# A change to a kernel

A Trainium2 kernel in Tile for eight cores. Each change is traced through the code before it is run; then its result is given, and at the end why.

## The inputs

From the reference program:

~~~python
kernel_name = 'mk_seq_postln_d1_jaxref_r4_5cb9ad'
_drawn_inputs = setup_float32
def setup_float32(seed: int=0):
    np.random.seed(seed)
    _w = jnp.asarray
    def _L0_attn_setup():
        import jax, jax.numpy as jnp
        import numpy as np
        B, S, E, H = (2, 512, 256, 16)
        D = E // H
        key = jax.random.key(0)
        ks = jax.random.split(key, 8)
        hidden_states = jax.random.normal(ks[0], (B, S, E), dtype=jnp.float32)
        Wq = jax.random.normal(ks[1], (E, E), dtype=jnp.float32) * 0.02
        Wk = jax.random.normal(ks[2], (E, E), dtype=jnp.float32) * 0.02
        Wv = jax.random.normal(ks[3], (E, E), dtype=jnp.float32) * 0.02
        bq = jnp.zeros((E,), jnp.float32)
        bk = jnp.zeros((E,), jnp.float32)
        bv = jnp.zeros((E,), jnp.float32)
        eye = jnp.eye(E, dtype=jnp.float32)
        Wfq = eye + jax.random.normal(ks[4], (E, E), dtype=jnp.float32) * 0.02
        Wfk = eye + jax.random.normal(ks[5], (E, E), dtype=jnp.float32) * 0.02
        bfq = jnp.zeros((E,), jnp.float32)
        bfk = jnp.zeros((E,), jnp.float32)
        return dict(hidden_states=hidden_states, Wq=Wq, bq=bq, Wk=Wk, bk=bk, Wv=Wv, bv=bv, Wfq=Wfq, bfq=bfq, Wfk=Wfk, bfk=bfk)
    _L0_attn_in = _L0_attn_setup()
    def _L0_ffn_setup():
        import jax, jax.numpy as jnp
        import numpy as np
        B, S, D, T = (4, 1024, 256, 8)
        key = jax.random.key(0)
        k1, k2, k3, k4 = jax.random.split(key, 4)
        x = jax.random.normal(k1, (B, S, D), dtype=jnp.float32)
        tile_sigs = jax.random.normal(k2, (T, D), dtype=jnp.float32)
        bound = 1.0 / np.sqrt(D)
        W = jax.random.uniform(k3, (T, D, D), minval=-bound, maxval=bound, dtype=jnp.float32)
        b = jax.random.uniform(k4, (T, D), minval=-bound, maxval=bound, dtype=jnp.float32)
        return {'x': x, 'tile_sigs': tile_sigs, 'W': W, 'b': b}
    _L0_ffn_in = _L0_ffn_setup()
    _d = {'L0_attn_hidden_states': _L0_attn_in['hidden_states'], 'L0_attn_Wq': _L0_attn_in['Wq'], 'L0_attn_bq': _L0_attn_in['bq'], 'L0_attn_Wk': _L0_attn_in['Wk'], 'L0_attn_bk': _L0_attn_in['bk'], 'L0_attn_Wv': _L0_attn_in['Wv'], 'L0_attn_bv': _L0_attn_in['bv'], 'L0_attn_Wfq': _L0_attn_in['Wfq'], 'L0_attn_bfq': _L0_attn_in['bfq'], 'L0_attn_Wfk': _L0_attn_in['Wfk'], 'L0_attn_bfk': _L0_attn_in['bfk'], 'L0_ffn_tile_sigs': _L0_ffn_in['tile_sigs'], 'L0_ffn_W': _L0_ffn_in['W'], 'L0_ffn_b': _L0_ffn_in['b']}
    _x0 = _d['L0_attn_hidden_states']
    _d['L0_attn_hidden_states'] = jax.random.normal(jax.random.fold_in(jax.random.key(0), 1), (4, 1024, 256), dtype=_x0.dtype)
    del _x0
    return _d
def setup_float32(seed=0):
    import zlib
    import numpy as np
    out = dict(_drawn_inputs(seed))
    spreads = {'L0_attn_bq': (0.0, 0.8),
     'L0_attn_bk': (0.0, 0.723),
     'L0_attn_bv': (0.0, 0.1),
     'L0_attn_bfq': (0.0, 0.414),
     'L0_attn_bfk': (0.0, 0.8)}
    factors = {'L0_attn_Wq': 3.13, 'L0_attn_Wfq': 3.15}
    for name, (base, spread) in spreads.items():
        noise = np.random.default_rng([zlib.crc32(name.encode()), seed]).standard_normal(out[name].shape)
        drawn = base * np.exp(spread * noise) if base else spread * noise
        out[name] = jnp.asarray(drawn.astype(out[name].dtype))
    for name, factor in factors.items():
        out[name] = (out[name] * factor).astype(out[name].dtype)
    return out
def setup_inputs():
    return {k: jnp.asarray(v).astype(jnp.bfloat16) for k, v in setup_float32(0).items()}
~~~

## The kernel

This version passes the check below.

~~~python
from contextlib import ExitStack
import concourse.bass as bass
from concourse import mybir
from concourse.libnrt import PhysicalAddress, logical_to_physical_core_id
from concourse.replica_groups import get_dma_mask_from_physical
ACT = mybir.ActivationFunctionType
ALU = mybir.AluOpType
AX = mybir.AxisListType
ET = mybir.EngineType
F32 = mybir.dt.float32
BF = mybir.dt.bfloat16
U32 = mybir.dt.uint32
EPS = 1e-5
PSUM = bass.MemoryType.PSUM
GROUPS = [list(range(8))]
def input_shard_spec():
    return {"L0_attn_hidden_states": (("core_a", "core_b"), "hbm", None)}
def kernel(tc, ins, outs):
    nc = tc.nc
    x_d = ins["L0_attn_hidden_states"]
    out_d = outs[0]
    pe, dve, act, pool = nc.tensor, nc.vector, nc.scalar, nc.gpsimd
    with (
        tc.tile_pool(name="const", bufs=1) as cp,
        tc.tile_pool(name="small", bufs=4) as sp,
        tc.tile_pool(name="xmp", bufs=4) as xp,
        tc.tile_pool(name="ps", bufs=8, space=PSUM) as ps,
        ExitStack() as es,
    ):
        def bank(shape, dt=F32):
            return ps.tile(shape, dt, name="b")
        wfk = cp.tile([128, 2, 256], BF, name="wfk")
        wk = cp.tile([128, 2, 256], BF, name="wk")
        x = cp.tile([128, 4, 256], BF, name="x")
        wv = cp.tile([128, 2, 256], BF, name="wv")
        wfq = cp.tile([128, 2, 256], BF, name="wfq")
        wq = cp.tile([128, 2, 256], BF, name="wq")
        wx = cp.tile([128, 8, 2, 256], BF, name="wx")
        bcol = cp.tile([128, 2, 2], BF, name="bcol")
        brow = cp.tile([128, 512], BF, name="brow")
        bvcol = cp.tile([128, 2], BF, name="bvcol")
        sig = cp.tile([8, 256], BF, name="sig")
        bx = cp.tile([128, 256], BF, name="bx")
        every = cp.tile([128, 4, 8, 256], BF, name="every")
        kvx = cp.tile([128, 2, 136], BF, name="kvx")
        ident = cp.tile([128, 128], BF, name="ident")
        ones = cp.tile([128, 512], BF, name="ones")
        dve.memset(ones[:], 1.0)
        dve.memset(brow[:], 0.0)
        dve.memset(bx[:], 0.0)
        rm = lambda n: ins[n][:, :].rearrange("(o p) m -> p o m", p=128)
        cm = lambda n: ins[n][:, :].rearrange("(p c) e -> p c e", c=2)
        xv = x_d[:, :, :].flatten().rearrange("(p j f) -> p j f", p=128, j=4)
        with tc.manual_schedule(engines={ET.Pool, ET.SP}):
            pool.memset(ident[:], 0.0)
            pool.affine_select(out=ident[:], in_=ident[:], compare_op=ALU.not_equal, fill=1.0, base=0, pattern=[[-1, 128]], channel_multiplier=1)
            nc.scalar.preload_act_table_set("natural_log_exp_and_others")
            nc.sync.dma_start(out=wfk[:], in_=rm("L0_attn_Wfk"))
            nc.scalar.dma_start(out=wk[:], in_=cm("L0_attn_Wk"))
            nc.sync.dma_start(out=x[:], in_=xv)
            nc.scalar.dma_start(out=wv[:], in_=rm("L0_attn_Wv"))
            nc.sync.dma_start(out=bcol[:, :, 0], in_=ins["L0_attn_bk"][:].rearrange("(p c) -> p c", c=2))
            nc.sync.dma_start(out=wfq[:], in_=rm("L0_attn_Wfq"))
            nc.sync.dma_start(out=wq[:], in_=cm("L0_attn_Wq"))
            pool.dma_start(out=brow[0:1, 0:256], in_=ins["L0_attn_bfk"][:].unsqueeze(0))
            pool.dma_start(out=bcol[:, :, 1], in_=ins["L0_attn_bq"][:].rearrange("(p c) -> p c", c=2))
            pool.dma_start(out=brow[0:1, 256:512], in_=ins["L0_attn_bfq"][:].unsqueeze(0))
            pool.dma_start(out=sig[:], in_=ins["L0_ffn_tile_sigs"][:, :])
            pool.dma_start(out=bvcol[:], in_=ins["L0_attn_bv"][:].rearrange("(c p) -> p c", p=128))
            pool.dma_start(out=bx[0:8, :], in_=ins["L0_ffn_b"][:, :])
            for h in range(4):
                nc.sync.dma_start(
                    out=wx[:, 2 * h : 2 * h + 2], in_=ins["L0_ffn_W"][2 * h : 2 * h + 2, :, :].rearrange("t (c p) e -> p t c e", p=128)
                )
        cc = es.enter_context(tc.collective(replica_groups=GROUPS, shared_outs=[kvx[:], every[:]], sems=5))
        bm = cp.tile([128, 136], BF, name="bm")
        pool.memset(bm[:], 1.0)
        bmv = bm[:, 0:128].rearrange("p (h d) -> p h d", d=16)
        bm8 = bm[:, 128:136]
        pool.affine_select(out=bm8, in_=bm8, compare_op=ALU.is_ge, fill=0.0, base=0, pattern=[[-16, 8]], channel_multiplier=1)
        pool.affine_select(out=bm8, in_=bm8, compare_op=ALU.is_ge, fill=0.0, base=15, pattern=[[16, 8]], channel_multiplier=-1)
        pool.affine_select(out=bmv, in_=bmv, compare_op=ALU.is_ge, fill=0.0, base=0, pattern=[[-16, 8], [0, 16]], channel_multiplier=1)
        pool.affine_select(out=bmv, in_=bmv, compare_op=ALU.is_ge, fill=0.0, base=15, pattern=[[16, 8], [0, 16]], channel_multiplier=-1)
        pidx = cp.tile([128, 1], F32, name="pidx")
        pool.iota(pidx[:], pattern=[[0, 1]], base=0, channel_multiplier=1, allow_small_or_imprecise_dtypes=True)
        inv128 = cp.tile([128, 128], BF, name="inv128")
        inv256 = cp.tile([128, 128], BF, name="inv256")
        epst = cp.tile([128, 1], F32, name="epst")
        cen0 = cp.tile([128, 128], BF, name="cen0")
        cen1 = cp.tile([128, 128], BF, name="cen1")
        xT = cp.tile([128, 2, 512], BF, name="xT")
        wfkT = cp.tile([128, 2, 256], BF, name="wfkT")
        wfqT = cp.tile([128, 2, 256], BF, name="wfqT")
        rhsk = cp.tile([128, 2, 512], BF, name="rhsk")
        rhsq = cp.tile([128, 2, 256], BF, name="rhsq")
        biask = cp.tile([128, 256], BF, name="biask")
        bvc = cp.tile([128, 2], BF, name="bvc")
        biasq = cp.tile([128, 256], BF, name="biasq")
        ek = cp.tile([128, 4, 256], BF, name="ek")
        va = cp.tile([128, 4, 2, 129], BF, name="va")
        kvo = cp.tile([128, 2, 136], BF, name="kvo")
        eq = cp.tile([128, 4, 256], BF, name="eq")
        qT = cp.tile([128, 2, 512], BF, name="qT")
        sgn = cp.tile([8, 256], BF, name="sgn")
        sgnT = cp.tile([128, 2, 8], BF, name="sgnT")
        sgnc = cp.tile([128, 2, 8], BF, name="sgnc")
        attn = cp.tile([128, 4, 256], BF, name="attn")
        attnT = cp.tile([128, 2, 512], BF, name="attnT")
        xcT = cp.tile([128, 2, 512], BF, name="xcT")
        sq = cp.tile([128, 2, 512], BF, name="sq")
        idxB = cp.tile([128, 512], BF, name="idxB")
        stdB = cp.tile([128, 512], F32, name="stdB")
        oh = cp.tile([128, 512], BF, name="oh")
        z = cp.tile([128, 4, 256], BF, name="z")
        HS = [slice(0, 256), slice(256, 512)]
        cen = [cen0, cen1]
        def js(j):
            return slice(j * 128, (j + 1) * 128)
        def filler(n, cols=512):
            for _ in range(n):
                pe.matmul(junk[:, 0:cols], ones[:, 0:128], ones[:, 0:cols], start=True, stop=True)
        def wT(src, strided, split):
            p = [bank([128, 256], BF) for _ in range(2)] if split else bank([128, 2, 256], BF)
            for c in range(2):
                for o in range(2):
                    blk = src[:, o, bass.DynSlice(c, 128, 2)] if strided else src[:, o, js(c)]
                    pe.transpose(p[c][:, js(o)] if split else p[:, c, js(o)], blk, ident[:])
            return p
        def product(w, wfT, split):
            p = [bank([128, 256]) for _ in range(2)] if split else bank([128, 2, 256])
            for i in range(2):
                for c in range(2):
                    pe.matmul(p[i][:] if split else p[:, i, :], w[:, c, js(i)], wfT[:, c, :], start=c == 0, stop=c == 1)
            return p
        def bias_mm(row, col, wfT):
            p = bank([128, 256])
            pe.matmul(p[:], ones[:, 0:128], row, start=True, stop=False)
            for c in range(2):
                pe.matmul(p[:], bcol[:, c, col : col + 1].to_broadcast([128, 128]), wfT[:, c, :], start=False, stop=c == 1)
            return p
        pk, nmk, zk, rz = [None] * 4, [None] * 4, [None] * 4, [None] * 4
        pv_ = [None] * 2
        def k_mm(j):
            pk[j] = bank([128, 256])
            for c in range(2):
                pe.matmul(pk[j][:], xT[:, c, js(j)], rhsk[:, c, 0:256], start=c == 0, stop=False)
            pe.matmul(pk[j][:], inv128[:], biask[:], start=False, stop=True)
        def v_mm(h):
            pv_[h] = bank([128, 2, 256])
            for jj in range(2):
                for c in range(2):
                    pe.matmul(pv_[h][:, jj, :], xT[:, c, js(2 * h + jj)], rhsk[:, c, 256:512], start=c == 0, stop=c == 1)
        def k_max(j):
            nmk[j] = sp.tile([128, 1], F32, name="nm")
            dve.tensor_reduce(nmk[j][:], pk[j][:], AX.X, ALU.max, negate=True)
        def k_exp(j):
            zk[j] = sp.tile([128, 1], F32, name="zk")
            act.activation(ek[:, j, :], pk[j][:], ACT.Exp, bias=nmk[j][:], accum_out=zk[j][:])
        def k_rz(j):
            rz[j] = sp.tile([128, 1], F32, name="rz")
            dve.reciprocal(rz[j][:], zk[j][:])
            pool.tensor_copy(va[:, j, :, 128], rz[j][:].to_broadcast([128, 2]))
        def v_scale(j, eng):
            src = pv_[j // 2][:, j % 2].rearrange("p (g d) -> p g d", g=2)
            if eng == "v":
                dve.tensor_scalar(va[:, j, :, 0:128], src, rz[j][:], None, ALU.mult)
            else:
                act.activation(va[:, j, :, 0:128], src, ACT.Copy, scale=rz[j][:])
        def kv_mm(kv, j):
            for g in range(2):
                pe.matmul(kv[:, g, 0:129], ek[:, j, js(g)], va[:, j, g, :], start=j == 0 and g == 0, stop=j == 3 and g == 1)
        pq, nmq = [None] * 4, [None] * 4
        def q_mm(j):
            pq[j] = bank([128, 256])
            for c in range(2):
                pe.matmul(pq[j][:], xT[:, c, js(j)], rhsq[:, c, :], start=c == 0, stop=False)
            pe.matmul(pq[j][:], inv128[:], biasq[:], start=False, stop=True)
        def q_max(j):
            nmq[j] = sp.tile([128, 1], F32, name="nm")
            dve.tensor_reduce(nmq[j][:], pq[j][:], AX.X, ALU.max, negate=True)
        def q_exp(j):
            act.activation(eq[:, j, :], pq[j][:], ACT.Exp, bias=nmq[j][:])
        def q_T(h):
            p = bank([128, 2, 256], BF)
            for jj in range(2):
                for g in range(2):
                    pe.transpose(p[:, g, js(jj)], eq[:, 2 * h + jj, js(g)], ident[:])
            return p
        def q_evac(h, p):
            dve.tensor_copy(qT[:, :, HS[h]], p[:])
        cx, xc, sc = [None] * 4, [None] * 2, [None] * 2
        def ctx(j, src):
            if src is kvo:
                cx[j] = bank([128, 2, 136])
            for g in range(2):
                pe.matmul(cx[j][:, g, :], qT[:, g, js(j)], src[:, g, :], start=src is kvo and g == 0, stop=src is kvx and g == 1)
        def xc_x(h):
            xc[h] = bank([128, 2, 256])
            for c in range(2):
                for i in range(2):
                    pe.matmul(xc[h][:, c, :], cen[c ^ i][:], xT[:, i, HS[h]], start=i == 0 and c == 0, stop=False)
                pe.matmul(xc[h][:, c, :], ident[:], bvc[:, c : c + 1].to_broadcast([128, 256]), start=False, stop=False)
        def scores_x(h):
            sc[h] = bank([128, 2, 10])
            for jj in range(2):
                for c in range(2):
                    pe.matmul(sc[h][:, jj, 0:8], xT[:, c, js(2 * h + jj)], sgnc[:, c, :], start=c == 0 and jj == 0, stop=False)
                    pe.matmul(sc[h][:, jj, 0:8], bvcol[:, c : c + 1].to_broadcast([128, 128]), sgnc[:, c, :], start=False, stop=False)
        def attn_out(h):
            rd = sp.tile([128, 2, 2, 8], F32, name="rd")
            for jj in range(2):
                dve.reciprocal(rd[:, jj], cx[2 * h + jj][:, :, 128:136])
            for jj in range(2):
                dve.tensor_tensor(
                    attn[:, 2 * h + jj, :].rearrange("p (g h d) -> p g h d", g=2, d=16),
                    cx[2 * h + jj][:, :, 0:128].rearrange("p g (h d) -> p g h d", d=16),
                    rd[:, jj].unsqueeze(3).to_broadcast([128, 2, 8, 16]),
                    ALU.mult,
                )
        def attn_T(h):
            p = bank([128, 2, 256], BF)
            for jj in range(2):
                for c in range(2):
                    pe.transpose(p[:, c, js(jj)], attn[:, 2 * h + jj, js(c)], ident[:])
            act.copy(attnT[:, :, HS[h]], p[:])
        def scores_attn(h):
            for jj in range(2):
                for c in range(2):
                    pe.matmul(sc[h][:, jj, 0:8], attnT[:, c, js(2 * h + jj)], sgnc[:, c, :], start=False, stop=c == 1 and jj == 1)
        def xc_attn(h):
            for c in range(2):
                for i in range(2):
                    pe.matmul(xc[h][:, c, :], cen[c ^ i][:], attnT[:, i, HS[h]], start=False, stop=i == 1 and c == 1)
        def xc_out(h):
            act.copy(xcT[:, :, HS[h]], xc[h][:])
        def route(h):
            mi = sp.tile([128, 2, 8], U32, name="mi")
            mx = sp.tile([128, 2, 8], F32, name="mx")
            for jj in range(2):
                dve.max(mx[:, jj], sc[h][:, jj, 0:8])
            for jj in range(2):
                dve.max_index(mi[:, jj, :], mx[:, jj], sc[h][:, jj, 0:8])
            di = sp.tile([128, 2, 128], BF, name="di")
            dve.tensor_tensor(di[:], ident[:].unsqueeze(1).to_broadcast([128, 2, 128]), mi[:, :, 0:1].to_broadcast([128, 2, 128]), ALU.mult)
            return di
        def route_out(h, di):
            pi = bank([128, 256])
            pe.matmul(pi[:], ones[:, 0:128], di[:], start=True, stop=True)
            act.copy(idxB[:, HS[h]], pi[:])
        def std(h):
            act.activation(sq[:, :, HS[h]], xc[h][:], ACT.Square)
            pv = bank([128, 256])
            for c in range(2):
                pe.matmul(pv[:], inv256[:], sq[:, c, HS[h]], start=c == 0, stop=c == 1)
            for jj in range(2):
                for c in range(2):
                    pe.matmul(sc[h][:, jj, 8:9], sq[:, c, js(2 * h + jj)], inv256[:, 0:1], start=c == 0, stop=c == 1)
            return pv
        def std_out(h, pv):
            lv = sp.tile([128, 256], F32, name="lvB")
            act.activation(lv[:], pv[:], ACT.Ln, bias=epst[:])
            act.activation(stdB[:, HS[h]], lv[:], ACT.Exp, scale=0.5)
        def onehot(h):
            dve.scalar_tensor_tensor(oh[:, HS[h]], idxB[:, HS[h]], pidx[:], stdB[:, HS[h]], ALU.is_equal, ALU.mult)
            e2 = sp.tile([128, 2], F32, name="e2")
            dve.tensor_scalar(e2[:], sc[h][:, :, 8], EPS, EPS, ALU.add, ALU.mult)
            return e2
        mks = {}
        def mask(h, t):
            if t < 8:
                mks[h, t] = xp.tile([128, 256], BF, name="mk")
                dve.tensor_scalar(mks[h, t][:], idxB[:, HS[h]], float(t), None, ALU.is_equal)
        def masked(h, t):
            xm = xp.tile([128, 2, 256], BF, name="xm")
            dve.tensor_tensor(xm[:], xcT[:, :, HS[h]], mks[h, t][:].unsqueeze(1).to_broadcast([128, 2, 256]), ALU.mult)
            return xm
        def ffn_begin(h):
            pz = [bank([128, 256]) for _ in range(2)]
            for jj in range(2):
                for c in range(2):
                    pe.matmul(pz[jj][:, js(c)], xcT[:, c, js(2 * h + jj)], ident[:], start=c == 0, stop=False)
            return pz
        def ffn_expert(pz, t, xm):
            for jj in range(2):
                for c in range(2):
                    pe.matmul(pz[jj][:], xm[:, c, js(jj)], wx[:, t, c, :], start=False, stop=False)
        def ffn_end(h, pz):
            for jj in range(2):
                pe.matmul(pz[jj][:], oh[:, js(2 * h + jj)], bx[:], start=False, stop=True)
        def ln2(h, pz, e2, eng):
            mv = sp.tile([128, 2, 2], F32, name="mv2")
            rs = sp.tile([128, 2], F32, name="rs2")
            st = sp.tile([128, 2, 6], F32, name="st2")
            for jj in range(2):
                dve.bn_stats(st[:, jj], pz[jj][:])
            for jj in range(2):
                dve.bn_aggr(mv[:, jj], st[:, jj])
            lv = sp.tile([128, 2], F32, name="lv")
            for jj in range(2):
                act.activation(lv[:, jj : jj + 1], mv[:, jj, 1:2], ACT.Ln, bias=e2[:, jj : jj + 1])
            act.activation(rs[:], lv[:], ACT.Exp, scale=-0.5)
            nmr = sp.tile([128, 2], F32, name="nmr")
            if eng == "v":
                dve.scalar_tensor_tensor(nmr[:, 0:1], mv[:, 0, 0:1], -1.0, rs[:, 0:1], ALU.mult, ALU.mult)
                act.activation(z[:, 2 * h], pz[0][:], ACT.Identity, scale=rs[:, 0:1], bias=nmr[:, 0:1])
                dve.tensor_scalar(z[:, 2 * h + 1], pz[1][:], mv[:, 1, 0:1], rs[:, 1:2], ALU.subtract, ALU.mult)
            else:
                dve.scalar_tensor_tensor(nmr[:], mv[:, :, 0], -1.0, rs[:], ALU.mult, ALU.mult)
                for jj in range(2):
                    act.activation(z[:, 2 * h + jj], pz[jj][:], ACT.Identity, scale=rs[:, jj : jj + 1], bias=nmr[:, jj : jj + 1])
        out_v = out_d[:, :, :].flatten().rearrange("(r p j f) -> j p r f", r=8, p=128, j=4)
        def emit(j):
            inc = cc.remote_dma_broadcast_einops(every[:, j], z[:, j, :], remote_sem=cc.sems[j], repeat="R p f -> S p R f")
            cc.wait_inc(cc.sems[j], inc, acquire=[every[:, j]])
            nc.sync.dma_start(out=out_v[j], in_=every[:, j])
        with tc.manual_schedule(engines={ET.PE, ET.DVE, ET.Activation}):
            dve.memset(inv128[:], 1.0 / 128)
            dve.memset(inv256[:], 1.0 / 256)
            dve.memset(cen1[:], -1.0 / 256)
            dve.memset(epst[:], EPS)
            dve.tensor_tensor(cen0[:], ident[:], cen1[:], ALU.add)
            junk = bank([128, 512])
            filler(4)
            p = wT(wfk, True, True)
            dve.tensor_copy(wfkT[:, 0], p[0][:])
            act.copy(wfkT[:, 1], p[1][:])
            filler(1)
            p = product(wk, wfkT, True)
            dve.tensor_copy(rhsk[:, 0, 0:256], p[0][:])
            act.copy(rhsk[:, 1, 0:256], p[1][:])
            pt = bank([128, 2, 512], BF)
            for j in range(4):
                for c in range(2):
                    pe.transpose(pt[:, c, js(j)], x[:, j, js(c)], ident[:])
            dve.tensor_copy(xT[:, :, 0:256], pt[:, :, 0:256])
            pb = bias_mm(brow[:, 0:256], 0, wfkT)
            p = wT(wv, False, False)
            act.copy(biask[:], pb[:])
            dve.tensor_copy(xT[:, :, 256:512], pt[:, :, 256:512])
            act.copy(rhsk[:, :, 256:512], p[:])
            k_mm(0)
            k_mm(1)
            p = wT(wfq, True, False)
            k_max(0)
            dve.tensor_copy(wfqT[:], p[:])
            k_exp(0)
            k_mm(2)
            k_mm(3)
            k_max(1)
            k_exp(1)
            v_mm(0)
            k_max(2)
            v_mm(1)
            pqw = product(wq, wfqT, False)
            k_exp(2)
            k_rz(0)
            pqb = bias_mm(brow[:, 256:512], 1, wfqT)
            k_max(3)
            k_exp(3)
            k_rz(1)
            v_scale(1, "v")
            v_scale(0, "s")
            kv = bank([128, 2, 136])
            kv_mm(kv, 0)
            kv_mm(kv, 1)
            act.copy(rhsq[:], pqw[:])
            k_rz(2)
            v_scale(2, "v")
            act.copy(biasq[:], pqb[:])
            k_rz(3)
            v_scale(3, "v")
            kv_mm(kv, 2)
            kv_mm(kv, 3)
            q_mm(0)
            q_mm(1)
            dve.tensor_tensor(kvo[:, :, 0:128], kv[:, :, 0:128], bm[:, 0:128].unsqueeze(1).to_broadcast([128, 2, 128]), ALU.mult)
            dve.tensor_tensor(kvo[:, :, 128:136], bm[:, 128:136].unsqueeze(1).to_broadcast([128, 2, 8]), kv[:, :, 128:129].to_broadcast([128, 2, 8]), ALU.mult)
            s_kv = cc.sems[4]
            for arm in tc.SwitchCoreId([ET.Pool], n=128):
                me = arm.logical % 8
                peer = logical_to_physical_core_id(arm.logical - me + (me ^ 1), arm.node_id_4)
                pa = PhysicalAddress.from_phys(peer, node_id=arm.node_id_4)
                mask_ = get_dma_mask_from_physical(arm.pa.phys, peer)
                cc.remote_dma(kvx[:], kvo[:], remote_sem=s_kv, pid=pa.pnc, routing_id=pa.rid, dma_engine_mask=mask_)
            cc.wait_inc(s_kv, 16, acquire=[kvx[:]])
            act.sign(sgn[:], sig[:])
            q_max(0)
            q_exp(0)
            q_max(1)
            q_exp(1)
            q_mm(2)
            q_mm(3)
            q_max(2)
            q_exp(2)
            pg = bank([128, 2, 8], BF)
            for c in range(2):
                pe.transpose(pg[:, c, :], sgn[:, js(c)], ident[0:8, 0:8])
            dve.tensor_copy(sgnT[:], pg[:])
            pt0 = q_T(0)
            q_evac(0, pt0)
            q_max(3)
            q_exp(3)
            pg = bank([128, 2, 9])
            for c in range(2):
                for i in range(2):
                    pe.matmul(pg[:, c, 0:8], cen[c ^ i][:], sgnT[:, i, :], start=i == 0, stop=i == 1)
                for i in range(2):
                    pe.matmul(pg[:, c, 8:9], cen[c ^ i][:], bvcol[:, i : i + 1], start=i == 0, stop=i == 1)
            dve.tensor_copy(sgnc[:], pg[:, :, 0:8])
            dve.tensor_copy(bvc[:], pg[:, :, 8])
            ctx(0, kvo)
            ctx(1, kvo)
            ctx(0, kvx)
            ctx(1, kvx)
            attn_out(0)
            scores_x(0)
            xc_x(0)
            pt1 = q_T(1)
            q_evac(1, pt1)
            attn_T(0)
            scores_attn(0)
            xc_attn(0)
            di0 = route(0)
            xc_out(0)
            for j in (2, 3):
                ctx(j, kvo)
                ctx(j, kvx)
            route_out(0, di0)
            attn_out(1)
            xc_x(1)
            scores_x(1)
            attn_T(1)
            scores_attn(1)
            xc_attn(1)
            pz0 = ffn_begin(0)
            mask(0, 0)
            mask(0, 1)
            for t in range(8):
                xm = masked(0, t)
                mask(0, t + 2)
                ffn_expert(pz0, t, xm)
                if t == 0:
                    pv0 = std(0)
                    std_out(0, pv0)
                    di1 = route(1)
                if t == 1:
                    xc_out(1)
                    route_out(1, di1)
                if t == 3:
                    pv1 = std(1)
                    std_out(1, pv1)
                    e20 = onehot(0)
            ffn_end(0, pz0)
            pz1 = ffn_begin(1)
            mask(1, 0)
            mask(1, 1)
            for t in range(8):
                xm = masked(1, t)
                mask(1, t + 2)
                ffn_expert(pz1, t, xm)
                if t == 1:
                    ln2(0, pz0, e20, "s")
                if t == 4:
                    e21 = onehot(1)
            ffn_end(1, pz1)
            ln2(1, pz1, e21, "v")
            for j in range(4):
                emit(j)
~~~

## The check

Each version is built for the chip and then run in the instruction-level simulator with its race detector on. The run must end, and the outputs must be finite and agree with the reference within bounds. A version can fail by a data race, a semaphore race, a deadlock, NaN or inf, wrong values, a read of memory that it has not written, or a refusal by the build. The simulator fills memory that was never written with NaN and refuses most reads of bytes that still belong to an earlier tile. Tile gives a tile its slot at its first write; tiles of one tag take their slots in the order in which the code first writes them, while other ready work may be reordered; a deadlock over slots is found when the kernel is built.

## Change 1, to the kernel above

~~~diff
--- before.py
+++ after.py
@@ -41,7 +41,7 @@
         bvcol = cp.tile([128, 2], BF, name="bvcol")
         sig = cp.tile([8, 256], BF, name="sig")
         bx = cp.tile([128, 256], BF, name="bx")
-        every = cp.tile([128, 4, 8, 256], BF, name="every")
+        every = cp.tile([128, 8, 4, 256], BF, name="every")
         kvx = cp.tile([128, 2, 136], BF, name="kvx")
         ident = cp.tile([128, 128], BF, name="ident")
         ones = cp.tile([128, 512], BF, name="ones")
@@ -56,10 +56,11 @@
             pool.affine_select(out=ident[:], in_=ident[:], compare_op=ALU.not_equal, fill=1.0, base=0, pattern=[[-1, 128]], channel_multiplier=1)
             nc.scalar.preload_act_table_set("natural_log_exp_and_others")
             nc.sync.dma_start(out=wfk[:], in_=rm("L0_attn_Wfk"))
-            nc.scalar.dma_start(out=wk[:], in_=cm("L0_attn_Wk"))
-            nc.sync.dma_start(out=x[:], in_=xv)
-            nc.scalar.dma_start(out=wv[:], in_=rm("L0_attn_Wv"))
-            nc.sync.dma_start(out=bcol[:, :, 0], in_=ins["L0_attn_bk"][:].rearrange("(p c) -> p c", c=2))
+            nc.scalar.dma_start(out=x[:, 0:2], in_=xv[:, 0:2])
+            nc.sync.dma_start(out=wk[:], in_=cm("L0_attn_Wk"))
+            nc.scalar.dma_start(out=bcol[:, :, 0], in_=ins["L0_attn_bk"][:].rearrange("(p c) -> p c", c=2))
+            nc.sync.dma_start(out=wv[:], in_=rm("L0_attn_Wv"))
+            nc.scalar.dma_start(out=x[:, 2:4], in_=xv[:, 2:4])
             nc.sync.dma_start(out=wfq[:], in_=rm("L0_attn_Wfq"))
             nc.sync.dma_start(out=wq[:], in_=cm("L0_attn_Wq"))
             pool.dma_start(out=brow[0:1, 0:256], in_=ins["L0_attn_bfk"][:].unsqueeze(0))
@@ -81,8 +82,10 @@
         pool.affine_select(out=bm8, in_=bm8, compare_op=ALU.is_ge, fill=0.0, base=15, pattern=[[16, 8]], channel_multiplier=-1)
         pool.affine_select(out=bmv, in_=bmv, compare_op=ALU.is_ge, fill=0.0, base=0, pattern=[[-16, 8], [0, 16]], channel_multiplier=1)
         pool.affine_select(out=bmv, in_=bmv, compare_op=ALU.is_ge, fill=0.0, base=15, pattern=[[16, 8], [0, 16]], channel_multiplier=-1)
-        pidx = cp.tile([128, 1], F32, name="pidx")
-        pool.iota(pidx[:], pattern=[[0, 1]], base=0, channel_multiplier=1, allow_small_or_imprecise_dtypes=True)
+        iota8 = cp.tile([128, 8], F32, name="iota8")
+        pool.iota(iota8[:], pattern=[[1, 8]], base=0, channel_multiplier=0, allow_small_or_imprecise_dtypes=True)
+        ohp = cp.tile([128, 4, 128], BF, name="ohp")
+        pool.memset(ohp[:], 0.0)
         inv128 = cp.tile([128, 128], BF, name="inv128")
         inv256 = cp.tile([128, 128], BF, name="inv256")
         epst = cp.tile([128, 1], F32, name="epst")
@@ -109,7 +112,6 @@
         xcT = cp.tile([128, 2, 512], BF, name="xcT")
         sq = cp.tile([128, 2, 512], BF, name="sq")
         idxB = cp.tile([128, 512], BF, name="idxB")
-        stdB = cp.tile([128, 512], F32, name="stdB")
         oh = cp.tile([128, 512], BF, name="oh")
         z = cp.tile([128, 4, 256], BF, name="z")
         HS = [slice(0, 256), slice(256, 512)]
@@ -140,6 +142,13 @@
             return p
         pk, nmk, zk, rz = [None] * 4, [None] * 4, [None] * 4, [None] * 4
         pv_ = [None] * 2
+        def k_mm_direct(j):
+            pk[j] = bank([128, 256])
+            pe.matmul(pk[j][:], ones[:, 0:128], brow[:, 0:256], start=True, stop=False)
+            for c in range(2):
+                pe.matmul(pk[j][:], bcol[:, c, 0:1].to_broadcast([128, 128]), wfkT[:, c, :], start=False, stop=False)
+            for c in range(2):
+                pe.matmul(pk[j][:], xT[:, c, js(j)], rhsk[:, c, 0:256], start=False, stop=c == 1)
         def k_mm(j):
             pk[j] = bank([128, 256])
             for c in range(2):
@@ -199,7 +208,6 @@
             for c in range(2):
                 for i in range(2):
                     pe.matmul(xc[h][:, c, :], cen[c ^ i][:], xT[:, i, HS[h]], start=i == 0 and c == 0, stop=False)
-                pe.matmul(xc[h][:, c, :], ident[:], bvc[:, c : c + 1].to_broadcast([128, 256]), start=False, stop=False)
         def scores_x(h):
             sc[h] = bank([128, 2, 10])
             for jj in range(2):
@@ -229,12 +237,14 @@
                     pe.matmul(sc[h][:, jj, 0:8], attnT[:, c, js(2 * h + jj)], sgnc[:, c, :], start=False, stop=c == 1 and jj == 1)
         def xc_attn(h):
             for c in range(2):
+                pe.matmul(xc[h][:, c, :], ident[:], bvc[:, c : c + 1].to_broadcast([128, 256]), start=False, stop=False)
                 for i in range(2):
                     pe.matmul(xc[h][:, c, :], cen[c ^ i][:], attnT[:, i, HS[h]], start=False, stop=i == 1 and c == 1)
         def xc_out(h):
             act.copy(xcT[:, :, HS[h]], xc[h][:])
+        mis, stds, e2s, oh8s = [None] * 2, [None] * 2, [None] * 2, [None] * 2
         def route(h):
-            mi = sp.tile([128, 2, 8], U32, name="mi")
+            mi = mis[h] = sp.tile([128, 2, 8], U32, name="mi")
             mx = sp.tile([128, 2, 8], F32, name="mx")
             for jj in range(2):
                 dve.max(mx[:, jj], sc[h][:, jj, 0:8])
@@ -249,22 +259,25 @@
             act.copy(idxB[:, HS[h]], pi[:])
         def std(h):
             act.activation(sq[:, :, HS[h]], xc[h][:], ACT.Square)
-            pv = bank([128, 256])
-            for c in range(2):
-                pe.matmul(pv[:], inv256[:], sq[:, c, HS[h]], start=c == 0, stop=c == 1)
             for jj in range(2):
                 for c in range(2):
                     pe.matmul(sc[h][:, jj, 8:9], sq[:, c, js(2 * h + jj)], inv256[:, 0:1], start=c == 0, stop=c == 1)
-            return pv
-        def std_out(h, pv):
-            lv = sp.tile([128, 256], F32, name="lvB")
-            act.activation(lv[:], pv[:], ACT.Ln, bias=epst[:])
-            act.activation(stdB[:, HS[h]], lv[:], ACT.Exp, scale=0.5)
+        def std_out(h):
+            lv = sp.tile([128, 2], F32, name="lvB")
+            act.activation(lv[:], sc[h][:, :, 8], ACT.Ln, bias=epst[:])
+            stds[h] = sp.tile([128, 2], F32, name="std")
+            act.activation(stds[h][:], lv[:], ACT.Exp, scale=0.5)
+        def onehot_eq(h):
+            oh8s[h] = sp.tile([128, 2, 8], F32, name="oh8")
+            dve.tensor_tensor(oh8s[h][:], iota8[:].unsqueeze(1).to_broadcast([128, 2, 8]), mis[h][:, :, 0:1].to_broadcast([128, 2, 8]), ALU.is_equal)
         def onehot(h):
-            dve.scalar_tensor_tensor(oh[:, HS[h]], idxB[:, HS[h]], pidx[:], stdB[:, HS[h]], ALU.is_equal, ALU.mult)
-            e2 = sp.tile([128, 2], F32, name="e2")
-            dve.tensor_scalar(e2[:], sc[h][:, :, 8], EPS, EPS, ALU.add, ALU.mult)
-            return e2
+            e2s[h] = sp.tile([128, 2], F32, name="e2")
+            dve.tensor_scalar(e2s[h][:], sc[h][:, :, 8], EPS, EPS, ALU.add, ALU.mult)
+            dve.tensor_tensor(ohp[:, 2 * h : 2 * h + 2, 0:8], oh8s[h][:], stds[h][:].unsqueeze(2).to_broadcast([128, 2, 8]), ALU.mult)
+            p = bank([128, 2, 128], BF)
+            for jj in range(2):
+                pe.transpose(p[:, jj, :], ohp[:, 2 * h + jj, :], ident[:])
+            act.copy(oh[:, HS[h]], p[:])
         mks = {}
         def mask(h, t):
             if t < 8:
@@ -274,45 +287,38 @@
             xm = xp.tile([128, 2, 256], BF, name="xm")
             dve.tensor_tensor(xm[:], xcT[:, :, HS[h]], mks[h, t][:].unsqueeze(1).to_broadcast([128, 2, 256]), ALU.mult)
             return xm
-        def ffn_begin(h):
-            pz = [bank([128, 256]) for _ in range(2)]
-            for jj in range(2):
-                for c in range(2):
-                    pe.matmul(pz[jj][:, js(c)], xcT[:, c, js(2 * h + jj)], ident[:], start=c == 0, stop=False)
-            return pz
-        def ffn_expert(pz, t, xm):
-            for jj in range(2):
-                for c in range(2):
-                    pe.matmul(pz[jj][:], xm[:, c, js(jj)], wx[:, t, c, :], start=False, stop=False)
-        def ffn_end(h, pz):
-            for jj in range(2):
-                pe.matmul(pz[jj][:], oh[:, js(2 * h + jj)], bx[:], start=False, stop=True)
-        def ln2(h, pz, e2, eng):
-            mv = sp.tile([128, 2, 2], F32, name="mv2")
-            rs = sp.tile([128, 2], F32, name="rs2")
-            st = sp.tile([128, 2, 6], F32, name="st2")
-            for jj in range(2):
-                dve.bn_stats(st[:, jj], pz[jj][:])
-            for jj in range(2):
-                dve.bn_aggr(mv[:, jj], st[:, jj])
-            lv = sp.tile([128, 2], F32, name="lv")
-            for jj in range(2):
-                act.activation(lv[:, jj : jj + 1], mv[:, jj, 1:2], ACT.Ln, bias=e2[:, jj : jj + 1])
-            act.activation(rs[:], lv[:], ACT.Exp, scale=-0.5)
-            nmr = sp.tile([128, 2], F32, name="nmr")
+        def masked1(j, t):
+            xm = xp.tile([128, 2, 128], BF, name="xm1")
+            dve.tensor_tensor(xm[:], xcT[:, :, js(j)], mks[j // 2, t][:, js(j % 2)].unsqueeze(1).to_broadcast([128, 2, 128]), ALU.mult)
+            return xm
+        pz = [None] * 4
+        def ffn_begin(j):
+            pz[j] = bank([128, 256])
+            for c in range(2):
+                pe.matmul(pz[j][:, js(c)], xcT[:, c, js(j)], ident[:], start=c == 0, stop=False)
+        def ffn_expert(j, t, xm, o):
+            for c in range(2):
+                pe.matmul(pz[j][:], xm[:, c, js(o)], wx[:, t, c, :], start=False, stop=False)
+        def ffn_end(j):
+            pe.matmul(pz[j][:], oh[:, js(j)], bx[:], start=False, stop=True)
+        mvs, rss = [None] * 4, [None] * 4
+        def ln2_stats(j):
+            st = sp.tile([128, 6], F32, name="st2")
+            dve.bn_stats(st[:], pz[j][:])
+            mvs[j] = sp.tile([128, 2], F32, name="mv2")
+            dve.bn_aggr(mvs[j][:], st[:])
+            lv = sp.tile([128, 1], F32, name="lv")
+            act.activation(lv[:], mvs[j][:, 1:2], ACT.Ln, bias=e2s[j // 2][:, j % 2 : j % 2 + 1])
+            rss[j] = sp.tile([128, 1], F32, name="rs2")
+            act.activation(rss[j][:], lv[:], ACT.Exp, scale=-0.5)
+        def ln2_out(j, eng):
             if eng == "v":
-                dve.scalar_tensor_tensor(nmr[:, 0:1], mv[:, 0, 0:1], -1.0, rs[:, 0:1], ALU.mult, ALU.mult)
-                act.activation(z[:, 2 * h], pz[0][:], ACT.Identity, scale=rs[:, 0:1], bias=nmr[:, 0:1])
-                dve.tensor_scalar(z[:, 2 * h + 1], pz[1][:], mv[:, 1, 0:1], rs[:, 1:2], ALU.subtract, ALU.mult)
+                dve.tensor_scalar(z[:, j], pz[j][:], mvs[j][:, 0:1], rss[j][:], ALU.subtract, ALU.mult)
             else:
-                dve.scalar_tensor_tensor(nmr[:], mv[:, :, 0], -1.0, rs[:], ALU.mult, ALU.mult)
-                for jj in range(2):
-                    act.activation(z[:, 2 * h + jj], pz[jj][:], ACT.Identity, scale=rs[:, jj : jj + 1], bias=nmr[:, jj : jj + 1])
-        out_v = out_d[:, :, :].flatten().rearrange("(r p j f) -> j p r f", r=8, p=128, j=4)
-        def emit(j):
-            inc = cc.remote_dma_broadcast_einops(every[:, j], z[:, j, :], remote_sem=cc.sems[j], repeat="R p f -> S p R f")
-            cc.wait_inc(cc.sems[j], inc, acquire=[every[:, j]])
-            nc.sync.dma_start(out=out_v[j], in_=every[:, j])
+                nmr = sp.tile([128, 1], F32, name="nmr")
+                dve.scalar_tensor_tensor(nmr[:], mvs[j][:, 0:1], -1.0, rss[j][:], ALU.mult, ALU.mult)
+                act.activation(z[:, j], pz[j][:], ACT.Identity, scale=rss[j][:], bias=nmr[:])
+        out_v = out_d[:, :, :].flatten().rearrange("(r p j f) -> p r j f", r=8, p=128, j=4)
         with tc.manual_schedule(engines={ET.PE, ET.DVE, ET.Activation}):
             dve.memset(inv128[:], 1.0 / 128)
             dve.memset(inv256[:], 1.0 / 256)
@@ -324,30 +330,34 @@
             p = wT(wfk, True, True)
             dve.tensor_copy(wfkT[:, 0], p[0][:])
             act.copy(wfkT[:, 1], p[1][:])
-            filler(1)
+            pt = bank([128, 2, 256], BF)
+            for j in range(2):
+                for c in range(2):
+                    pe.transpose(pt[:, c, js(j)], x[:, j, js(c)], ident[:])
+            dve.tensor_copy(xT[:, :, 0:256], pt[:])
             p = product(wk, wfkT, True)
             dve.tensor_copy(rhsk[:, 0, 0:256], p[0][:])
             act.copy(rhsk[:, 1, 0:256], p[1][:])
-            pt = bank([128, 2, 512], BF)
-            for j in range(4):
-                for c in range(2):
-                    pe.transpose(pt[:, c, js(j)], x[:, j, js(c)], ident[:])
-            dve.tensor_copy(xT[:, :, 0:256], pt[:, :, 0:256])
+            pvt = wT(wv, False, False)
+            k_mm_direct(0)
+            pt = bank([128, 2, 256], BF)
+            for j in range(2):
+                for c in range(2):
+                    pe.transpose(pt[:, c, js(j)], x[:, 2 + j, js(c)], ident[:])
             pb = bias_mm(brow[:, 0:256], 0, wfkT)
-            p = wT(wv, False, False)
+            act.copy(rhsk[:, :, 256:512], pvt[:])
+            k_max(0)
             act.copy(biask[:], pb[:])
-            dve.tensor_copy(xT[:, :, 256:512], pt[:, :, 256:512])
-            act.copy(rhsk[:, :, 256:512], p[:])
-            k_mm(0)
+            dve.tensor_copy(xT[:, :, 256:512], pt[:])
             k_mm(1)
-            p = wT(wfq, True, False)
-            k_max(0)
-            dve.tensor_copy(wfqT[:], p[:])
             k_exp(0)
             k_mm(2)
+            k_max(1)
+            act.sign(sgn[:], sig[:])
+            p = wT(wfq, True, False)
             k_mm(3)
-            k_max(1)
             k_exp(1)
+            dve.tensor_copy(wfqT[:], p[:])
             v_mm(0)
             k_max(2)
             v_mm(1)
@@ -356,21 +366,33 @@
             k_rz(0)
             pqb = bias_mm(brow[:, 256:512], 1, wfqT)
             k_max(3)
+            pg = bank([128, 2, 8], BF)
+            for c in range(2):
+                pe.transpose(pg[:, c, :], sgn[:, js(c)], ident[0:8, 0:8])
             k_exp(3)
             k_rz(1)
             v_scale(1, "v")
             v_scale(0, "s")
+            dve.tensor_copy(sgnT[:], pg[:])
+            act.copy(rhsq[:], pqw[:])
             kv = bank([128, 2, 136])
             kv_mm(kv, 0)
             kv_mm(kv, 1)
-            act.copy(rhsq[:], pqw[:])
             k_rz(2)
             v_scale(2, "v")
             act.copy(biasq[:], pqb[:])
             k_rz(3)
             v_scale(3, "v")
             kv_mm(kv, 2)
+            pg = bank([128, 2, 9])
+            for c in range(2):
+                for i in range(2):
+                    pe.matmul(pg[:, c, 0:8], cen[c ^ i][:], sgnT[:, i, :], start=i == 0, stop=i == 1)
+                for i in range(2):
+                    pe.matmul(pg[:, c, 8:9], cen[c ^ i][:], bvcol[:, i : i + 1], start=i == 0, stop=i == 1)
             kv_mm(kv, 3)
+            dve.tensor_copy(sgnc[:], pg[:, :, 0:8])
+            dve.tensor_copy(bvc[:], pg[:, :, 8])
             q_mm(0)
             q_mm(1)
             dve.tensor_tensor(kvo[:, :, 0:128], kv[:, :, 0:128], bm[:, 0:128].unsqueeze(1).to_broadcast([128, 2, 128]), ALU.mult)
@@ -383,7 +405,6 @@
                 mask_ = get_dma_mask_from_physical(arm.pa.phys, peer)
                 cc.remote_dma(kvx[:], kvo[:], remote_sem=s_kv, pid=pa.pnc, routing_id=pa.rid, dma_engine_mask=mask_)
             cc.wait_inc(s_kv, 16, acquire=[kvx[:]])
-            act.sign(sgn[:], sig[:])
             q_max(0)
             q_exp(0)
             q_max(1)
@@ -392,31 +413,20 @@
             q_mm(3)
             q_max(2)
             q_exp(2)
-            pg = bank([128, 2, 8], BF)
-            for c in range(2):
-                pe.transpose(pg[:, c, :], sgn[:, js(c)], ident[0:8, 0:8])
-            dve.tensor_copy(sgnT[:], pg[:])
+            q_max(3)
+            xc_x(0)
             pt0 = q_T(0)
             q_evac(0, pt0)
-            q_max(3)
             q_exp(3)
-            pg = bank([128, 2, 9])
-            for c in range(2):
-                for i in range(2):
-                    pe.matmul(pg[:, c, 0:8], cen[c ^ i][:], sgnT[:, i, :], start=i == 0, stop=i == 1)
-                for i in range(2):
-                    pe.matmul(pg[:, c, 8:9], cen[c ^ i][:], bvcol[:, i : i + 1], start=i == 0, stop=i == 1)
-            dve.tensor_copy(sgnc[:], pg[:, :, 0:8])
-            dve.tensor_copy(bvc[:], pg[:, :, 8])
+            scores_x(0)
             ctx(0, kvo)
             ctx(1, kvo)
             ctx(0, kvx)
             ctx(1, kvx)
             attn_out(0)
-            scores_x(0)
-            xc_x(0)
             pt1 = q_T(1)
             q_evac(1, pt1)
+            xc_x(1)
             attn_T(0)
             scores_attn(0)
             xc_attn(0)
@@ -425,44 +435,78 @@
             for j in (2, 3):
                 ctx(j, kvo)
                 ctx(j, kvx)
+            scores_x(1)
             route_out(0, di0)
             attn_out(1)
-            xc_x(1)
-            scores_x(1)
             attn_T(1)
             scores_attn(1)
             xc_attn(1)
-            pz0 = ffn_begin(0)
+            ffn_begin(0)
+            ffn_begin(1)
             mask(0, 0)
             mask(0, 1)
             for t in range(8):
                 xm = masked(0, t)
                 mask(0, t + 2)
-                ffn_expert(pz0, t, xm)
+                for j in range(2):
+                    ffn_expert(j, t, xm, j)
                 if t == 0:
-                    pv0 = std(0)
-                    std_out(0, pv0)
+                    std(0)
+                if t == 2:
                     di1 = route(1)
-                if t == 1:
                     xc_out(1)
+                    std_out(0)
+                    onehot_eq(0)
+                if t == 3:
                     route_out(1, di1)
-                if t == 3:
-                    pv1 = std(1)
-                    std_out(1, pv1)
-                    e20 = onehot(0)
-            ffn_end(0, pz0)
-            pz1 = ffn_begin(1)
+                    std(1)
+                    onehot_eq(1)
+                if t == 5:
+                    onehot(0)
+                    std_out(1)
+            ffn_end(0)
+            ffn_end(1)
+            ffn_begin(2)
             mask(1, 0)
             mask(1, 1)
             for t in range(8):
-                xm = masked(1, t)
+                xm = masked1(2, t)
                 mask(1, t + 2)
-                ffn_expert(pz1, t, xm)
-                if t == 1:
-                    ln2(0, pz0, e20, "s")
+                ffn_expert(2, t, xm, 0)
+                if t == 2:
+                    ln2_stats(0)
+                if t == 3:
+                    ln2_stats(1)
+                    onehot(1)
+                if t == 5:
+                    ln2_out(0, "s")
+                if t == 6:
+                    ln2_out(1, "s")
+            ffn_end(2)
+            ffn_begin(3)
+            for t in range(8):
+                xm = masked1(3, t)
+                ffn_expert(3, t, xm, 0)
                 if t == 4:
-                    e21 = onehot(1)
-            ffn_end(1, pz1)
-            ln2(1, pz1, e21, "v")
-            for j in range(4):
-                emit(j)
+                    ln2_stats(2)
+                if t == 7:
+                    ln2_out(2, "s")
+            ffn_end(3)
+            ln2_stats(3)
+            ln2_out(3, "v")
+            pieces = [(0, 2), (2, 3), (3, 4)]
+            for arm in tc.SwitchCoreId([ET.Pool, ET.SP], n=128):
+                me = arm.logical % 8
+                base = arm.logical - me
+                phys = [logical_to_physical_core_id(base + r, arm.node_id_4) for r in range(8)]
+                if me:
+                    pa = PhysicalAddress.from_phys(phys[0], node_id=arm.node_id_4)
+                    mask_ = get_dma_mask_from_physical(phys[me], phys[0])
+                    for i, (lo, hi) in enumerate(pieces):
+                        cc.remote_dma(every[:, me, lo:hi], z[:, lo:hi], remote_sem=cc.sems[i], pid=pa.pnc, routing_id=pa.rid, dma_engine_mask=mask_)
+                else:
+                    inc = sum(bin(get_dma_mask_from_physical(phys[r], phys[0])).count("1") for r in range(1, 8))
+                    for i, (lo, hi) in enumerate(pieces):
+                        cc.wait_inc(cc.sems[i], inc, acquire=[every[:, 1:8, lo:hi]])
+                        nc.sync.dma_start(out=out_v[:, 0:1, lo:hi], in_=z[:, lo:hi].unsqueeze(1))
+                        nc.sync.dma_start(out=out_v[:, 1:8, lo:hi], in_=every[:, 1:8, lo:hi])
~~~

### Trace

1. The hunks, in order.
   - `every` goes from [128,4,8,256] to [128,8,4,256], the same bytes.
   - The loads are shuffled between the SP and Activation queues, and `x` is loaded in two halves.
   - `pidx` becomes `iota8` [128,8] F32, and `ohp` [128,4,128] BF is added and zeroed by Pool.
   - `stdB` [128,512] F32 goes.
   - `k_mm_direct` is added: one bank, bias through `brow`/`bcol`.
   - The `bvc` matmul moves from `xc_x` to `xc_attn`.
   - `route` keeps `mi` in `mis`. `std` loses its bank. `std_out`, `onehot_eq` and `onehot` work on [128,2] and [128,2,8] tiles, and `onehot` adds a transpose bank.
   - `masked1(j, t)` is added with tag `xm1` in `xp`. The FFN functions become per `j`, with one bank `pz[j]` each, and `ln2` splits in two.
   - `emit` goes and `out_v` becomes `p r j f`.
   - The prologue and the q/ctx part are reordered, and `sgnT`/`sgnc`/`bvc` come earlier.
   - The FFN loops become one loop over tiles 0 and 1 together, one over tile 2 and one over tile 3.
   - The tail becomes a gather to core 0 with three semaphores.

2. Loads. Do both halves of `x` have writers before their reads? `x[:, 0:2]` is read by the first transposes and `x[:, 2:4]` by the second set, `x[:, 2 + j, js(c)]`. Both DMAs are issued in the first block. `bcol[:, :, 0]` is still loaded, now from Activation. Closed by `nc.scalar.dma_start(out=x[:, 2:4], in_=xv[:, 2:4])`.

3. `k_mm_direct(0)`. The first matmul has `start=True` and full width [128,256]. Its left side is ones, and `brow` rows 1..127 are zero by `dve.memset(brow[:], 0.0)`, so the contraction yields row 0, which is bfk. The two `bcol` matmuls add bk through `wfkT`, then x times `rhsk` ends with `stop=c == 1`. That is the sum `bias_mm` plus `k_mm` gave. `xT[:, :, 0:256]` is written before it. The values hold.

4. Prologue banks (tag `b`, eight slots). First writes: junk, two for wfk, `pt`, two for the product, `pvt`, `pk[0]`, which is eight. The ninth is the second `pt`. Junk's last use is now `filler(4)`, since `filler(1)` is removed, and the wfk banks are evacuated into `wfkT` before `product`. Earlier slots are released by earlier instructions, so no wait points forward.

5. `xc` accumulation. In `xc_x`, c=0, i=0 has `start=True`. The c=1 matmuls find clear bits and overwrite, as the Trainium skill states for a matmul without `first_mm` where the bit is clear. `xc_attn` then adds the `bvc` matmul with `start=False` onto set bits. `dve.tensor_copy(bvc[:], pg[:, :, 8])` is traced far earlier. The order of addition changes, the sum does not.

6. `std` and the scores share a bank. The column-8 matmuls with c=0 use `start=True`, which clears the bits of the whole 2 KiB bank, not the data. For h=0 the scores were complete and routed before `std(0)`. For h=1, `di1 = route(1)` is at t == 2 and `std(1)` at t == 3, so columns 0..7 are no longer accumulated. For jj=1 the clear hits jj=0's finished column, whose data stays. Closed.

7. New operands. `onehot_eq` compares F32 `iota8` with the U32 `mis[h][:, :, 0:1]`, both SBUF on VectorE, which converts integers to fp32; indices 0..7 are exact. `ohp` columns 8..127 are zeroed by `pool.memset(ohp[:], 0.0)`, so the transpose gives zeros in rows 8..127, and `bx` is zero there as well. `onehot(0)` at t == 5 follows `std_out(0)` and `onehot_eq(0)` at t == 2. In the second loop `onehot(1)` at t == 3 follows `std_out(1)`.

8. FFN banks. Around `attn_T(1)` the live ones are `xc[0]` (read by `std(0)` later), `sc[0]`, `xc[1]`, `sc[1]`, `cx[2]`, `cx[3]`, `pi` and the transpose bank: eight. `cx[2]`, `cx[3]` and `pi` have their readers traced before, so `pz[0]` and `pz[1]` get slots. Later `sc[0]` ends at `onehot(0)` and the `xc` banks at `std`. No forward wait appears in PSUM.

9. Small tags. `lv`, `mv2`, `rs2` and `st2` each have at most four tiles in four slots.

10. The masks, tag `mk` in `xp`. Pool line: `tc.tile_pool(name="xmp", bufs=4) as xp`, which no hunk alters. `mks[h, t] = xp.tile([128, 256], BF, name="mk")` makes sixteen tiles over the run in four slots.
    First loop, h=0. t=0: masks 0 and 1 exist, `masked(0, 0)` reads mask 0, `mask(0, 2)` is written. t=4: `mask(0, 6)` takes the slot of mask (0,2), whose only reader `masked(0, 2)` ran at t=2. t=7: `mask(0, 9)` does nothing. This loop is fine.
    Second loop, h=1. `mask(1, 0)` and `mask(1, 1)` replace (0,4) and (0,5). t=0: `masked1(2, 0)` reads (1,0), then `mask(1, 2)`. t=1: `masked1(2, 1)`, then `mask(1, 3)`. The four slots now hold (1,0), (1,1), (1,2) and (1,3). t=2: `masked1(2, 2)`, then `mask(1, 4)` needs a fifth slot.

11. Is any of those four free at `mask(1, 4)`? The third loop reads them again: `xm = masked1(3, t)` reads `mks[j // 2, t]` with j=3, that is `mks[1, t]` for t = 0..7. So the last reader of (1,0) is `masked1(3, 0)`, that of (1,1) is `masked1(3, 1)`, and so on. A tile's slot is given back only after all its accessors.
    `mask(1, 4)` is a `dve.tensor_scalar` and `masked1(3, 0)` a `dve.tensor_tensor`. Both are traced inside `tc.manual_schedule(engines={ET.PE, ET.DVE, ET.Activation})`, so VectorE keeps the written order, and its queue is strict FIFO by the Trainium skill. `mask(1, 4)` stands ahead of `masked1(3, 0)` on that queue and waits for a release that only `masked1(3, 0)` and its like can cause. Neither can move.

12. Could it instead be a stale read, with (1,4) written over (1,0)? That would need a slot reused before its accessors are done; the wait prevents it, so the result is a cycle. Could another tag give relief? `xm1` is separate from `mk`, so it neither uses nor frees these slots. In the earlier version `masked(1, t)` read both halves at once and no mask outlived its trip, so four slots sufficed; splitting tile 3 into its own loop lengthens every h=1 mask's life and wants eight.

13. Tail. Each of cores 1..7 sends pieces (0,2), (2,3), (3,4) into `every[:, me, lo:hi]` on core 0, at disjoint addresses. Core 0 waits on `cc.sems[i]`, one semaphore per piece, and sums the mask bits of seven senders; `sems[4]` stays for `kvx`. `out_v[:, 0:1, lo:hi]` is [128,1,n,256], as is `z[:, lo:hi].unsqueeze(1)`. Whether the increment equals the sum of mask bits is not printed; it does not decide, since execution never gets there.

14. Weighing. The value changes in steps 3, 5, 6 and 7 hold, and the tail is reached last. The slot cycle over `mk` is met on every schedule, because VectorE order is fixed and the tag has four slots, and it is found when the kernel is built. The forecast is a deadlock at `mask(1, 4)`.

Verdict before the run: it deadlocks (chance of passing: 3 in 100).

### Result

The version deadlocked.

~~~text
concourse.bass_interp.DeadlockException: Deadlock detected!
Tile mk_753 (needed by I-754, InstTensorScalarPtr from kernel.py::285) is waiting for a slot of tag 'mk' (without tag= or offset=, a tile's tag is its name) of pool 'xmp' (bufs=4); all of that tag's slots are held by mk_735, mk_737, mk_741, mk_747.
If the tiles on a line above must be live at the same time, raise bufs= for their tag or give some of them another tag.
Core 0, ins I-758, InstBNStats from kernel.py::307 deadlocked waiting for instruction I-754, InstTensorScalarPtr from kernel.py::285 to start in instruction I-758
Core 0, ins I-760, InstBNStatsAggregate from kernel.py::309 deadlocked waiting for instruction I-758, InstBNStats from kernel.py::307 to complete in instruction I-760
Core 0, ins I-762, InstActivation from kernel.py::311 deadlocked waiting for instruction I-760, InstBNStatsAggregate from kernel.py::309 to complete in instruction I-762
Core 0, ins I-764, InstActivation from kernel.py::313 deadlocked waiting for instruction I-762, InstActivation from kernel.py::311 to complete in instruction I-764
Core 0, ins I-766, InstTensorTensor from kernel.py::292 deadlocked waiting for instruction I-760, InstBNStatsAggregate from kernel.py::309 to start in instruction I-766
Core 0, ins I-768, InstTensorScalarPtr from kernel.py::285 deadlocked waiting for instruction I-766, InstTensorTensor from kernel.py::292 to start in instruction I-768
Core 0, ins I-768, InstTensorScalarPtr from kernel.py::285 deadlocked waiting for instruction I-754, InstTensorScalarPtr from kernel.py::285 to start in instruction I-768
Core 0, ins I-769, InstMatmult from kernel.py::301 deadlocked waiting for instruction I-766, InstTensorTensor from kernel.py::292 to complete in instruction I-769
Core 0, ins I-770, InstMatmult from kernel.py::301 deadlocked waiting for instruction I-766, InstTensorTensor from kernel.py::292 to complete in instruction I-770
Core 0, ins I-770, InstMatmult from kernel.py::301 d
~~~

## Trying a fix

Steps 10 and 11 found this fault: `mk_753`, written by I-754, is `mask(1, 4)`, and the holders `mk_735`, `mk_737`, `mk_741` and `mk_747` are masks 0 to 3 of h=1. Eight must live together, so a second four-slot tag supplies the rest.

~~~diff
--- before.py
+++ after.py
@@ -282,5 +282,5 @@
         def mask(h, t):
             if t < 8:
-                mks[h, t] = xp.tile([128, 256], BF, name="mk")
+                mks[h, t] = xp.tile([128, 256], BF, name=f"mk{t // 4}")
                 dve.tensor_scalar(mks[h, t][:], idxB[:, HS[h]], float(t), None, ALU.is_equal)
         def masked(h, t):
~~~

Tags `mk0` and `mk1` each hold four masks of one half; their h=0 readers all stand before the h=1 writes, so nothing waits on a later `masked1`. Four more slots of 512 bytes add 2 KiB per partition, which fits. The PSUM count stays within eight. The risk is the tail that the deadlock hid: the count taken from the DMA masks, and an output written only by core 0. Chance of passing: 76 in 100.

The patched version passed the check.

The pass confirms that `mk0` and `mk1`, four slots each, hold all eight half-1 masks until `masked1(3, t)` reads them, and that the tail's count matches in the simulator; the patched version was not run on a chip. The patch cures the fault for the check. It adds no order and keeps the split loops; it gives up 2 KiB per partition.

## Why change 1 failed

The deciding rule comes from the stated check and the message: a tile waits at its first write for a slot of its tag, and `bufs` bounds how many tiles of that tag can be live. In the kernel before the change, `masked(1, t)` was each half-1 mask's only reader, in trip t, so at most two of them had a read still to come at any point of VectorE's order.

On a chip. The build stops while the instructions are being ordered, so no program exists and nothing reaches a chip.

The trace in hindsight. Steps 10 and 11 decided it, and they hold; the message confirms tag, pool, count and the stuck instruction.

Step 5 says too much of the c=1 matmuls in `xc_x`: only the one with i=0 finds clear bits and overwrites. The one with i=1 finds the bits that i=0 set and adds, which is what the sum needs.

Step 13 left the semaphore increment open as unprinted. The failing build does not reach it; the patched version passed with that tail unaltered, which settles it for the simulator.

To carry over. When a loop over two tiles is split into two loops that share per-trip tiles, recount how many tiles of that tag stay live until the second loop reads them, and compare with `bufs` under the fixed engine order.
